# A change to a kernel

A Trainium2 kernel in raw Bass. Each change is traced through the code before it is run; then its result is given, and at the end why.

## The inputs

From the reference program:

~~~python
kernel_name = 'mk_gnn_preln_d2_gnn_r64_dba9a5'
~~~

The reference program's inputs, by name, type and shape:

~~~text
x: float32 [100000, 16]
src: int32 [50000]
dst: int32 [50000]
edge_attr_16: float32 [50000, 16]
edge_attr_8: float32 [50000, 8]
L0_gnn_W1: float32 [8, 64]
L0_gnn_b1: float32 [64]
L0_gnn_W2: float32 [64, 256]
L0_gnn_b2: float32 [256]
L0_gnn_root: float32 [16, 16]
L0_gnn_bias: float32 [16]
L0_gnn_ln_w: float32 [16]
L0_gnn_ln_b: float32 [16]
L1_gnn_W_msg: float32 [16, 256]
L1_gnn_b_msg: float32 [256]
L1_gnn_W_attn: float32 [16, 256]
L1_gnn_b_attn: float32 [256]
~~~

## The kernel

This version passes the check below. Parts that the changes do not touch are left out, as marked.

~~~python
from contextlib import ExitStack
import concourse.bass as bass
from concourse import mybir
F32 = mybir.dt.float32
I32 = mybir.dt.int32
BF16 = mybir.dt.bfloat16
ALU = mybir.AluOpType
ACT = mybir.ActivationFunctionType
X = mybir.AxisListType.X
N = 100000
E = 50000
C = 16
P = 125
T = E // P
CT = 8
CE = CT * P
NCH = T // CT
NP = N // P
NS = NP // NCH
W = C * C
HID = 64
K8 = 8
ENDS = 2 * T
EP = 100
EG = ENDS // EP
SPLITC = E // 8 // (NCH // 2)
NB = 10
NN = NP // NB
EPS = 1e-5
SKIP = float(1 << 20)
BIG = 3.0e38
LINKS1 = 52
STEPS = NCH * 4
class Chain:
    def __init__(self, sem):
        self.sem, self.count, self.loop = sem, 0, None
    def next(self):
        self.count += 1
        if self.loop is None:
            return self.count
        i, first, per = self.loop
        return i * per + (self.count - first * per)
    def enter(self, i, first, per):
        self.loop = (i, first, per)
        self.start = self.count
    def leave(self, times):
        per = self.loop[2]
        assert self.count - self.start == per, (self.count, self.start, per)
        self.count = self.start + times * per
        self.loop = None
def gnn_kernel(nc, x, src_cols, dst, dst_cols, ends, end_cols, ea16T, ea8T, W1, b1, W2, b2, root, bias, ln_w, ln_b,
               Wm, bm, Wa, ba, ident, fold, out, part=2):
    agg_tab = nc.dram_tensor("agg_tab", [N, C + 1], F32, kind="Internal").ap()
    ft_tab = nc.dram_tensor("ft_tab", [N, C], F32, kind="Internal").ap()
    x1_tab = nc.dram_tensor("x1_tab", [N, C], F32, kind="Internal").ap()
    stack_tab = nc.dram_tensor("stack_tab", [6 * C, E], BF16, kind="Internal").ap()
    flag_tab = nc.dram_tensor("flag_tab", [E], F32, kind="Internal").ap()
    row_tab = nc.dram_tensor("row_tab", [4, T, 2, W], F32, kind="Internal").ap()
    with ExitStack() as ctx:
        def sb(name, shape, dt=F32):
            return ctx.enter_context(nc.sbuf_tensor(name, shape, dt))
        def sem(name):
            return ctx.enter_context(nc.semaphore(name))
        def sem2(name):
            return [sem(f"{name}_even"), sem(f"{name}_odd")]
        hb = sb("hb", [P, NP * C])
        ident_sb = sb("ident_sb", [128, 128])
        fold_sb = sb("fold_sb", [128, C])
        w1_sb = sb("w1_sb", [K8, HID])
        b1_sb = sb("b1_sb", [HID, 1])
        w2_sb = sb("w2_sb", [HID + 1, W])
        root_sb = sb("root_sb", [128, 128])
        bias_row = sb("bias_row", [1, 128])
        ones_row = sb("ones_row", [1, P])
        lnw_sb = sb("lnw_sb", [P, C])
        lnb_sb = sb("lnb_sb", [P, C])
        wf_sb = sb("wf_sb", [C + 1, 2 * W])
        wres = sb("wres", [C + 1, 2 * W])
        wpart = sb("wpart", [C + 1, 3, 2 * W], BF16)
        wstack = sb("wstack", [6 * C + 3, 2 * W], BF16)
# ... lines 81 to 86 left out
        ARENA = 27400
        arena = sb("arena", [128, ARENA])
        place = [0]
        def carve(rows, cols, dt=F32):
            words = cols if dt != BF16 else cols // 2
            a = arena[0:rows, place[0]:place[0] + words]
            place[0] += words
            assert place[0] <= ARENA, place[0]
            return a if dt == F32 else a.bitcast(dt)
        rr = carve(P, NP * C)
        base = place[0]
        xin = [carve(P, (CT + NS) * C).rearrange("p (t c) -> p t c", c=C) for _ in range(2)]
        hx = carve(P, (CT + NS) * C).rearrange("p (t c) -> p t c", c=C)
        sq = carve(P, (CT + NS) * C).rearrange("p (t c) -> p t c", c=C)
        st = carve(P, 4 * (CT + NS)).rearrange("p (k t) -> p k t", k=4)
        src0 = [carve(P, CT, I32) for _ in range(2)]
        ea8 = [carve(K8, CE) for _ in range(2)]
        dstb = [carve(P, CE, I32) for _ in range(2)]
        hid = [carve(HID + 1, CE) for _ in range(2)]
# ... lines 106 to 113 left out
        spr = carve(128, SPLITC)
        spb = carve(128, 3 * SPLITC, BF16).rearrange("p (k n) -> p k n", k=3)
        end_seg = carve(EP, EG * (C + 1)).rearrange("p (g c) -> p g c", g=EG)
        top0 = place[0]
        place[0] = 0
        d_i = carve(P, T, I32)
        d_next = carve(P, T, I32)
# ... lines 121 to 157 left out
        MT = [carve(P, 2 * W).rearrange("p (t w) -> p t w", t=2) for _ in range(2)]
# ... lines 159 to 179 left out
        bank = [ctx.enter_context(nc.psum_tensor(f"bank{i}", [128, 512], F32)) for i in range(8)]
        s_const = sem("s_const")
        s_dload = sem("s_dload")
        s_zero = sem("s_zero")
        s_zeroed = sem("s_zeroed")
# ... lines 185 to 187 left out
        s_root0 = sem("s_root0")
        s_ones = sem("s_ones")
        s_pad = sem("s_pad")
        s_wsplit = sem("s_wsplit")
        s_wstack = sem("s_wstack")
        s_dve = sem("s_dve")
        s_act = sem("s_act")
        s_cols = sem("s_cols")
        l0_in = sem2("l0_in")
        l0_got = sem2("l0_got")
        l0_z = sem("l0_z")
        l0_h = sem("l0_h")
        l0_w = sem("l0_w")
        l0_prod = sem("l0_prod")
        l0_hx = sem("l0_hx")
        l0_ht = sem("l0_ht")
        l0_htc = sem("l0_htc")
        l0_root = sem("l0_root")
        l0_rootc = sem("l0_rootc")
        l0_msg = sem("l0_msg")
        l0_seg = sem("l0_seg")
        l0_segc = sem("l0_segc")
# ... lines 210 to 269 left out
        def wait_pos(eng, s, value):
            if not (isinstance(value, int) and value <= 0):
                eng.wait_ge(s, value)
        def valid(i, k):
            return not isinstance(i, int) or 0 <= 8 * i + k < STEPS
        def run_slots(eng, slot, chain=None, links=0):
            turns = STEPS // 8
            for k in range(16):
# ... lines 278 to 289 left out
        def both(a):
            return a.rearrange("p (t w) -> p t w", t=2)
        block = ctx.enter_context(nc.Block())
        def bcast_rows(ap, rows, cols):
            return ap.rearrange("(a n) -> a n", a=1).broadcast_to([rows, cols])
        x_part = x.rearrange("(p n) c -> p (n c)", p=P)
        @block.sync
        def _(sp):
            def load(i, b):
                c = 2 * i + b
                if not (isinstance(i, int) and i == 0):
                    sp.wait_ge(l0_msg, c - 1)
                    sp.wait_ge(l0_seg, c - 1)
                sp.dma_start(src0[b], src_cols[:, bass.ds(c * CT, CT)]).then_inc(l0_in[b], 16)
                sp.dma_start(ea8[b], ea8T[:, bass.ds(c * CE, CE)]).then_inc(l0_in[b], 16)
                sp.dma_start(dstb[b], bcast_rows(dst[bass.ds(c * CE, CE)], P, CE)).then_inc(l0_in[b], 16)
                sp.dma_start(xin[b][:, CT:, :].rearrange("p t c -> p (t c)"),
                             x_part[:, bass.ds(c * NS * C, NS * C)]).then_inc(l0_in[b], 16)
                if b == 1:
                    if not (isinstance(i, int) and i == 0):
                        sp.wait_ge(sp_done, i)
                    sp.dma_start(spx, ea16T.rearrange("c (b n) -> (c b) n", b=8)[:, bass.ds(i * SPLITC, SPLITC)]
                                 ).then_inc(sp_in, 16)
# ... lines 313 to 318 left out
            ):
                sp.dma_start(dst_ap, src_ap).then_inc(s_dload, 16)
            sp.wait_ge(s_pad, 1)
            sp.dma_start(d_next[0:P - 1, :], dst_cols[1:P, :]).then_inc(s_dload, 16)
            for dst_ap, src_ap in (
                (ident_sb[:, :], ident), (fold_sb[:, :], fold), (w1_sb[:, :], W1),
                (b1_sb[:, :], b1.rearrange("(h a) -> h a", a=1)), (w2_sb[0:HID, :], W2),
                (w2_sb[HID:HID + 1, :], b2.rearrange("(a n) -> a n", a=1)),
                (lnw_sb[:, :], bcast_rows(ln_w, P, C)), (lnb_sb[:, :], bcast_rows(ln_b, P, C)),
                (wf_sb[0:C, 0:W], Wm), (wf_sb[0:C, W:2 * W], Wa),
                (wf_sb[C:C + 1, 0:W], bm.rearrange("(a n) -> a n", a=1)),
                (wf_sb[C:C + 1, W:2 * W], ba.rearrange("(a n) -> a n", a=1)),
            ):
                sp.dma_start(dst_ap, src_ap).then_inc(s_const, 16)
            sp.wait_ge(s_root0, 1)
            for n in range(8):
                sp.dma_start(root_sb[n * C:(n + 1) * C, n * C:(n + 1) * C], root).then_inc(s_const, 16)
                sp.dma_start(bias_row[0:1, n * C:(n + 1) * C], bias.rearrange("(a n) -> a n", a=1)).then_inc(s_const, 16)
            load(0, 1)
            with sp.Fori(1, NCH // 2) as i:
                load(i, 0)
                load(i, 1)
            sp.wait_ge(l0_put[0], 128 * (NCH // 2))
            sp.wait_ge(l0_put[1], 128 * (NCH // 2))
            sp.wait_ge(l0_end, 16 * EG)
            sp.wait_ge(l0_rootc, NCH)
            sp.wait_ge(sp_out, 96 * (NCH // 2))
            for k in range(NB):
                if k >= 2:
# ... lines 348 to 357 left out
            def load1(i, k):
                c, b = 2 * i + k // 4, (k % 8) // 4
                wait_pos(sp, l1_A, 8 * (c - 1))
                sp.sem_inc(l1_sp, 1)
                wait_pos(sp, l1_M, 4 * (c - 1))
                sp.sem_inc(l1_sp, 1)
                sp.dma_start(stk[b][0:6 * C, :], stack_tab[:, bass.ds(c * CE, CE)]).then_inc(l1_in[b], 16)
                sp.dma_start(flg[b], bcast_rows(flag_tab[bass.ds(c * CE, CE)], 128, CE)).then_inc(l1_in[b], 16)
                sp.dma_start(dsb[b], bcast_rows(dst[bass.ds(c * CE, CE)], P, CE)).then_inc(l1_in[b], 16)
            def load_idx(i, k):
                c, b = 2 * i + k // 4, (k % 8) // 4
                wait_pos(sp, l1_pre, c - 1)
                sp.sem_inc(l1_sp, 1)
                sp.dma_start(src1[b], src_cols[:, bass.ds(c * CT, CT)]).then_inc(l1_idx[b], 16)
            def rows_of(m, i, k):
                return row_tab[m, bass.ds(16 * i + 2 * k, 2), :, :].rearrange("t q w -> q t w")
# ... lines 374 to 403 left out
            for m in range(4):
                sp.dma_start(rows4[m], row_tab[m, :, :, :].rearrange("t q w -> (t q) w")
                             .rearrange("(g p) w -> p g w", p=EP)).then_inc(b_in, 16)
            sp.wait_ge(l1_put[0], 128 * (NCH // 2))
            sp.wait_ge(l1_put[1], 128 * (NCH // 2))
            sp.wait_ge(b_put, 16 * EG)
            for k in range(NB + 2):
# ... lines 411 to 423 left out
        def _(pool):
            pool.memset(root_sb[:, :], 0.0).then_inc(s_root0, 1)
            pool.memset(zero, 0.0).then_inc(s_zero, 1)
            def gather(i, b):
                pool.wait_ge(l0_in[b], 64 * (i + 1))
                pool.sem_inc(l0_gate, 1)
                for t in range(CT):
                    pool.indirect_dma_start(out=xin[b][:, t, :], out_offset=None, in_=x,
                                            in_offset=bass.IndirectOffsetOnAxis(ap=src0[b][:, t:t + 1], axis=0)
                                            ).then_inc(l0_got[b], 16)
            def scatter(i, b):
                pool.wait_ge(l0_segc, 2 * i + b + 1)
                pool.wait_ge(l0_sc, 2 * i + b + 1)
                pool.sem_inc(l0_gate, 1)
                for t in range(CT):
                    pool.indirect_dma_start(out=agg_tab, out_offset=bass.IndirectOffsetOnAxis(ap=sc0[b][:, t:t + 1], axis=0),
                                            in_=segs[b][:, t, :], in_offset=None,
                                            bounds_check=N - 1, oob_is_err=False).then_inc(l0_put[b], 16)
            gather(0, 0)
            gather(0, 1)
            pool.wait_ge(s_zeroed, 128)
            with pool.Fori(1, NCH // 2) as i:
                gather(i, 0)
                scatter(i - 1, 0)
# ... lines 448 to 450 left out
            scatter(NCH // 2 - 1, 1)
            pool.wait_ge(l0_runc, 1)
            for g in range(EG):
                pool.indirect_dma_start(out=agg_tab, out_offset=bass.IndirectOffsetOnAxis(ap=idx_e[:, g:g + 1], axis=0),
                                        in_=end_seg[:, g, :], in_offset=None,
                                        bounds_check=N - 1, oob_is_err=False).then_inc(l0_end, 16)
            for k in range(NB):
                pool.wait_ge(n_silu, k + 1)
                pool.wait_ge(n_in[k % 2], 32 * (k // 2 + 1))
                pool.tensor_tensor(hb[:, k * NN * C:(k + 1) * NN * C], ns[0].rearrange("p n c -> p (n c)"),
                                   xn[k % 2].rearrange("p n c -> p (n c)"), ALU.add).then_inc(n_x1, 1)
            if part == 1:
                return
            pool.wait_ge(s_zeroed_ft, 128)
            pool.wait_ge(n_out, 16 * NB)
            def gather1(i, d):
                b = d % 2
                pool.wait_ge(l1_idx[b], 16 * (i + d // 2 + 1))
                wait_pos(pool, l1_pre, 2 * i + d - 1)
                pool.sem_inc(l1_gate, 1)
                for t in range(CT):
                    pool.indirect_dma_start(out=rows1[b][:, t, :], out_offset=None, in_=x1_tab,
                                            in_offset=bass.IndirectOffsetOnAxis(ap=src1[b][:, t:t + 1], axis=0)
                                            ).then_inc(l1_got[b], 16)
            def scatter1(i, d):
                b = d % 2
                pool.wait_ge(l1_Fc, 2 * i + d + 1)
                pool.wait_ge(l1_sc, 2 * i + d + 1)
                pool.sem_inc(l1_gate, 1)
                for t in range(CT):
                    pool.indirect_dma_start(out=ft_tab, out_offset=bass.IndirectOffsetOnAxis(ap=sc1[b][:, t:t + 1], axis=0),
                                            in_=fts[b][:, t, :], in_offset=None,
                                            bounds_check=N - 1, oob_is_err=False).then_inc(l1_put[b], 16)
            for c in range(3):
                gather1(0, c)
# ... lines 486 to 491 left out
            for c in range(NCH - 4, NCH):
                scatter1(0, c)
            pool.wait_ge(b_fc, 1)
            for g in range(EG):
                pool.indirect_dma_start(out=ft_tab, out_offset=bass.IndirectOffsetOnAxis(ap=idx_e[:, g:g + 1], axis=0),
                                        in_=end_ft[:, g, :], in_offset=None,
                                        bounds_check=N - 1, oob_is_err=False).then_inc(b_put, 16)
        @block.tensor
        def _(pe):
            pe.wait_ge(s_const, 16 * 28)
            pe.wait_ge(s_ones, 1)
            def weights(i, b, s):
                c = 2 * i + b
                if not (isinstance(i, int) and i == 0 and b == 0 and s < 2):
                    pe.wait_ge(l0_prod, 4 * c + s - 1)
                for k in range(2):
                    t = 2 * s + k
                    ins = pe.matmul(bank[s % 2][0:P, k * W:(k + 1) * W], hid[b][:, t * P:(t + 1) * P], w2_sb[:, :],
                                    start=True, stop=True)
                ins.then_inc(l0_w, 1)
            def chunk(i, b):
                c = 2 * i + b
                pe.wait_ge(l0_in[b], 64 * (i + 1))
                if not (isinstance(i, int) and i == 0 and b == 0):
                    pe.wait_ge(l0_h, c)
                for k in range(2):
                    ins = pe.matmul(bank[2 + k][0:HID, 0:CE // 2], w1_sb[:, :], ea8[b][:, k * CE // 2:(k + 1) * CE // 2],
                                    start=True, stop=True)
                ins.then_inc(l0_z, 1)
                pe.wait_ge(l0_h, c + 1)
                weights(i, b, 0)
                weights(i, b, 1)
                pe.wait_ge(l0_hx, c + 1)
                if not (isinstance(i, int) and i == 0 and b == 0):
                    pe.wait_ge(l0_htc, c)
                for g in range(2):
                    ins = pe.transpose(bank[4][:, g * 128:g * 128 + P],
                                       hx[:, CT + 8 * g:CT + 8 * g + 8, :].rearrange("p t c -> p (t c)"),
                                       ident_sb[0:P, 0:P])
                ins.then_inc(l0_ht, 1)
                weights(i, b, 2)
                weights(i, b, 3)
                pe.wait_ge(l0_htc, c + 1)
                if not (isinstance(i, int) and i == 0 and b == 0):
                    pe.wait_ge(l0_rootc, c)
                for g in range(2):
                    pe.matmul(bank[5][0:P, g * 128:(g + 1) * 128], hT[:, g, :], root_sb[:, :], start=True, stop=False)
                    ins = pe.matmul(bank[5][0:P, g * 128:(g + 1) * 128], ones_row[:, :], bias_row[:, :],
                                    start=False, stop=True)
                ins.then_inc(l0_root, 1)
                pe.wait_ge(l0_msg, c + 1)
                if not (isinstance(i, int) and i == 0 and b == 0):
                    pe.wait_ge(l0_segc, c)
                for t in range(CT):
                    pe.matmul(bank[6][0:P, t * (C + 1):(t + 1) * (C + 1)], S0[b][:, t, :], msg[b][:, t, :],
                              start=True, stop=True)
                    ins = pe.matmul(bank[7][0:C + 1, 2 * t:2 * t + 2], msg[b][:, t, :], S0[b][:, t, 0:P:P - 1],
                                    start=True, stop=True)
                ins.then_inc(l0_seg, 1)
            chunk(0, 0)
            chunk(0, 1)
            with pe.Fori(1, NCH // 2) as i:
                chunk(i, 0)
                chunk(i, 1)
            pe.wait_ge(l0_run, 1)
            for g in range(EG):
                ins = pe.transpose(bank[6][0:EP, g * (C + 1):(g + 1) * (C + 1)], bound0[:, g * EP:(g + 1) * EP],
                                   ident_sb[0:C + 1, 0:C + 1])
            ins.then_inc(l0_runT, 1)
            if part == 1:
                return
            pe.wait_ge(s_wstack, 16 * 9)
            pe.wait_ge(l1_ones, 1)
            pe.wait_ge(l0_runc, 1)
            def edge_weights(i, k):
                b, s = (k % 8) // 4, k % 4
                n = 8 * i + k
                if s == 0:
                    if isinstance(i, int):
                        pe.wait_ge(l1_in[b], 48 * (n // 8 + 1))
                    else:
                        pe.wait_ge(l1_in[b], 48 * (i + k // 8 + 1))
                for t in range(2):
                    wait_pos(pe, l1_e, 2 * n + t - 1)
                    pe.matmul(bank[t][0:P, :], stk[b][:, (2 * s + t) * P:(2 * s + t + 1) * P], wstack[:, :],
                              start=True, stop=True).then_inc(l1_A, 1)
            def slot(i, k):
                if valid(i, k):
# ... lines 580 to 630 left out
            pe.wait_ge(b_row, 2)
            pe.wait_ge(l1_Fc, NCH)
            for j in range(12):
                m, h, r = j // 4, j // 2 % 2, j % 2
# ... lines 635 to 647 left out
        def _(act):
            def clear(tab, w, zeroed):
                eighth = NP * w // 8
                for k in range(8):
                    act.dma_start(tab.rearrange("(p n) c -> p (n c)", p=P)[:, k * eighth:(k + 1) * eighth],
                                  zero[:, 0:eighth]).then_inc(zeroed, 16)
            act.wait_ge(s_zero, 1)
            act.wait_ge(s_dload, 16 * 8)
            clear(agg_tab, C + 1, s_zeroed)
            act.wait_ge(s_flag, 1)
            act.dma_start(flag_tab.rearrange("(p n) -> p n", p=100), dq).then_inc(s_flagst, 16)
            act.wait_ge(s_wsplit, 1)
            for j, k in enumerate((0, 1, 0, 1, 2, 0)):
                act.dma_start(wstack[j * C:(j + 1) * C, :], wpart[0:C, k, :]).then_inc(s_wstack, 16)
            for k in range(3):
                act.dma_start(wstack[6 * C + k:6 * C + k + 1, :], wpart[C:C + 1, k, :]).then_inc(s_wstack, 16)
            act.wait_ge(s_const, 16 * 28)
            act.wait_ge(s_cols, 1)
            act.wait_ge(s_flagst, 16)
            def chunk(i, b):
                c = 2 * i + b
                act.wait_ge(l0_z, c + 1)
                if not (isinstance(i, int) and i == 0):
                    act.wait_ge(l0_w, 4 * (c - 1))
                z = [bank[2 + k][0:HID, 0:CE // 2] for k in range(2)]
                for k in range(2):
                    ins = nc.scalar.activation(hid[b][0:HID, k * CE // 2:(k + 1) * CE // 2], z[k], ACT.Silu,
                                               bias=b1_sb[:, 0:1])
                ins.then_inc(l0_h, 1)
                act.wait_ge(l0_ht, c + 1)
                if not (isinstance(i, int) and i == 0 and b == 0):
                    act.wait_ge(l0_root, c)
                nc.scalar.activation(hT, bank[4][:, 0:256].rearrange("p (g e) -> p g e", g=2)[:, :, 0:P],
                                     ACT.Copy).then_inc(l0_htc, 1)
                act.wait_ge(l0_root, c + 1)
                nc.scalar.activation(rr[:, bass.ds(c * NS * C, NS * C)], bank[5][0:P, 0:NS * C],
                                     ACT.Copy).then_inc(l0_rootc, 1)
                act.wait_ge(l0_seg, c + 1)
                if not (isinstance(i, int) and i == 0):
                    act.wait_ge(l0_put[b], 128 * i)
                nc.scalar.activation(bound0[:, bass.ds(c * 2 * CT, 2 * CT)], bank[7][0:C + 1, 0:2 * CT], ACT.Copy)
                nc.scalar.activation(segs[b].rearrange("p t c -> p (t c)"), bank[6][0:P, 0:CT * (C + 1)],
                                     ACT.Copy).then_inc(l0_segc, 1)
                if b == 1:
                    act.wait_ge(sp_done, i + 1)
                    for j, k in enumerate((0, 0, 1, 1, 0, 2)):
                        act.dma_start(stack_tab[j * C:(j + 1) * C, :].rearrange("c (b n) -> (c b) n", b=8)
                                      [:, bass.ds(i * SPLITC, SPLITC)], spb[:, k, :]).then_inc(sp_out, 16)
            chunk(0, 0)
            chunk(0, 1)
            clear(ft_tab, C, s_zeroed_ft)
            with act.Fori(1, NCH // 2) as i:
                chunk(i, 0)
                chunk(i, 1)
            act.wait_ge(l0_runT, 1)
            nc.scalar.activation(end_seg.rearrange("p g c -> p (g c)"), bank[6][0:EP, 0:EG * (C + 1)],
                                 ACT.Copy).then_inc(l0_runc, 1)
            for k in range(NB):
# ... lines 706 to 708 left out
                if k:
                    act.wait_ge(n_x1, k)
                nc.scalar.activation(ns[0], nz[k % 2], ACT.Silu).then_inc(n_silu, 1)
                if k:
                    act.dma_start(x1_tab.rearrange("(p n) c -> p (n c)", p=P)[:, (k - 1) * NN * C:k * NN * C],
# ... lines 714 to 777 left out
        def _(dve):
            ch = Chain(s_dve)
            V = nc.vector
            def link(ins):
                ins.then_inc(s_dve, 1)
                dve.wait_ge(s_dve, ch.next())
            def rstd(y, v, t, total):
                link(V.tensor_scalar(v, total, 1.0 / C, EPS, ALU.mult, ALU.add))
                link(V.tensor_scalar(y.bitcast(I32), v.bitcast(I32), -0.5, 1597463007.0, ALU.mult, ALU.add))
                for _ in range(3):
                    link(V.scalar_tensor_tensor(t, y, -0.5, v, ALU.mult, ALU.mult))
                    link(V.tensor_tensor(t, t, y, ALU.mult))
                    link(V.scalar_tensor_tensor(y, t, 1.5, y, ALU.add, ALU.mult))
            def wide(a, rows):
                return a.rearrange("p (n a) -> p n a", a=1).broadcast_to([P, rows, C])
            V.memset(d_next, -1).then_inc(s_pad, 1)
# ... lines 794 to 796 left out
            V.memset(ones_row[:, :], 1.0).then_inc(s_ones, 1)
            dve.wait_ge(s_dload, 16 * 8)
            link(V.tensor_copy(c1, d_i))
            link(V.tensor_copy(col_f[:, :, 0, :], c1.rearrange("p (c t) -> p c t", t=CT)))
# ... lines 801 to 821 left out
                                 ALU.is_equal))
            link(V.tensor_scalar(dq, dq, 2.0, -1.0, ALU.mult, ALU.add))
            V.tensor_scalar(dq, dq, BIG, None, ALU.mult).then_inc(s_flag, 1)
            dve.wait_ge(s_const, 16 * 28)
            link(V.tensor_copy(wpart[:, 0, :], wf_sb[:, :]))
            link(V.tensor_tensor(wres[:, :], wf_sb[:, :], wpart[:, 0, :], ALU.subtract))
            link(V.tensor_copy(wpart[:, 1, :], wres[:, :]))
            link(V.tensor_tensor(wres[:, :], wres[:, :], wpart[:, 1, :], ALU.subtract))
            V.tensor_copy(wpart[:, 2, :], wres[:, :]).then_inc(s_wsplit, 1)
            V.memset(sc0[0], 0).then_inc(s_cols, 1)
            R = CT + NS
            def layernorm(xi, b_c):
                tot, v, y, t = (st[:, k, :] for k in range(4))
                link(V.tensor_reduce(tot, xi, X, ALU.add))
                link(V.tensor_scalar(tot, tot, -1.0 / C, None, ALU.mult))
                link(V.tensor_tensor(xi, xi, wide(tot, R), ALU.add))
                link(V.tensor_tensor(sq, xi, xi, ALU.mult))
                link(V.tensor_reduce(tot, sq, X, ALU.add))
                rstd(y, v, t, tot)
                link(V.tensor_tensor(sq, xi, wide(y, R), ALU.mult))
            def chunk(i, b):
                c = 2 * i + b
                dve.wait_ge(l0_got[b], 128 * (i + 1))
                dve.wait_ge(l0_in[b], 64 * (i + 1))
                layernorm(xin[b], c)
                if not (isinstance(i, int) and i == 0 and b == 0):
                    dve.wait_ge(l0_ht, c)
                ins = V.tensor_scalar(hx, sq, 0.0, None, ALU.max)
                ins.then_inc(l0_hx, 1)
                dve.wait_ge(l0_hx, c + 1)
                V.tensor_tensor(hb[:, bass.ds(c * NS * C, NS * C)].rearrange("p (n c) -> p n c", c=C), hx[:, CT:, :],
                                lnb_sb[:, :].rearrange("p (a c) -> p a c", a=1).broadcast_to([P, NS, C]), ALU.add)
                link(V.tensor_copy(dc0, col_f[:, bass.ds(c, 1), 0, :].rearrange("p a t -> p (a t)")))
                if not (isinstance(i, int) and i == 0):
                    dve.wait_ge(l0_seg, c - 1)
                V.tensor_tensor(S0[b], dstb[b].rearrange("p (t e) -> p t e", e=P),
                                dc0.rearrange("p (t a) -> p t a", a=1).broadcast_to([P, CT, P]), ALU.is_equal)
                for s in range(4):
                    dve.wait_ge(l0_w, 4 * c + s + 1)
                    V.tensor_tensor(prod[s % 2].rearrange("p (r o) -> p r o", o=C),
                                    bank[s % 2][0:P, :].rearrange("p (r o) -> p r o", o=C),
                                    hx[:, 2 * s:2 * s + 2, :].rearrange("p t (c a) -> p (t c) a", a=1)
                                    .broadcast_to([P, 2 * C, C]), ALU.mult).then_inc(l0_prod, 1)
                    dve.wait_ge(l0_prod, 4 * c + s + 1)
                    ins = V.tensor_reduce(msg[b][:, 2 * s:2 * s + 2, 0:C],
                                          prod[s % 2].rearrange("p (t i o) -> p t o i", t=2, i=C), X, ALU.add)
                ins.then_inc(l0_msg, 1)
                if not (isinstance(i, int) and i == 0):
                    dve.wait_ge(l0_put[b], 128 * i)
                V.tensor_copy(sc0[b], col_i[:, bass.ds(c, 1), :].rearrange("p a t -> p (a t)")).then_inc(l0_sc, 1)
                if b == 1:
                    dve.wait_ge(sp_in, 16 * (i + 1))
                    if not (isinstance(i, int) and i == 0):
                        dve.wait_ge(sp_out, 96 * i)
                    link(V.tensor_copy(spb[:, 0, :], spx))
                    link(V.tensor_tensor(spr, spx, spb[:, 0, :], ALU.subtract))
                    link(V.tensor_copy(spb[:, 1, :], spr))
                    link(V.tensor_tensor(spr, spr, spb[:, 1, :], ALU.subtract))
                    V.tensor_copy(spb[:, 2, :], spr).then_inc(sp_done, 1)
            before = ch.count
            chunk(0, 0)
            chunk(0, 1)
            per = ch.count - before
            with dve.Fori(1, NCH // 2) as i:
                ch.enter(i, 1, per)
                chunk(i, 0)
                chunk(i, 1)
            ch.leave(NCH // 2 - 1)
            dve.wait_ge(l0_segc, NCH)
            link(V.tensor_tensor(bound0[:, :], bound0[:, :], live_e[0:C + 1, :], ALU.mult))
            V.tensor_tensor_scan(bound0[:, :], same_e[0:C + 1, :], bound0[:, :], 0.0, ALU.mult, ALU.add
                                 ).then_inc(l0_run, 1)
            for k in range(NB):
# ... lines 895 to 903 left out
                link(V.tensor_scalar(tot, tot, -1.0 / C, None, ALU.mult))
                V.tensor_tensor(nt, nt, wide(tot, NN), ALU.add).then_inc(n_sq, 1)
                dve.wait_ge(n_sqd, k + 1)
                link(V.tensor_reduce(tot, nq, X, ALU.add))
# ... lines 908 to 913 left out
                V.tensor_tensor(z, nt, hb[:, k * NN * C:(k + 1) * NN * C].rearrange("p (n c) -> p n c", c=C),
                                ALU.add).then_inc(n_z, 1)
                dve.wait_ge(n_z, k + 1)
            if part == 1:
# ... lines 918 to 922 left out
            def prelude(i, b):
# ... lines 924 to 934 left out
                wait_pos(dve, l1_L, c - 1)
                V.tensor_scalar(h1[b], sq1, 0.0, None, ALU.max).then_inc(l1_pre, 1)
                link(V.tensor_copy(dc1[b], col_f[:, bass.ds(c, 1), :, :].rearrange("p a k t -> p (a k) t")))
            def same_segment(i, b):
                c = 2 * i + b
                wait_pos(dve, l1_F, 4 * (c - 1))
                V.tensor_tensor(Sm[b], dsb[b].rearrange("p (t e) -> p t e", e=P),
                                dc1[b][:, 0, :].rearrange("p (t a) -> p t a", a=1).broadcast_to([P, CT, P]),
                                ALU.is_equal).then_inc(l1_S, 1)
            def slot(i, k):
                if valid(i, k) and k % 4 == 0:
                    prelude(i, k // 4)
                if valid(i, k):
                    n, b, s = 8 * i + k, k // 4, k % 4
                    wait_pos(dve, l1_rowd[k % 2], 16 * (n - 6 - k % 2))
                    for t in range(2):
                        dve.wait_ge(l1_A, 2 * n + t + 1)
                        V.tensor_tensor(En[k % 8][:, t, :, :].rearrange("p m (i o) -> p m i o", o=C),
                                        bank[t][0:P, :].rearrange("p (m i o) -> p m i o", m=2, o=C),
                                        h1[b][:, 2 * s + t, :].rearrange("p (m i o) -> p m i o", m=1, o=1)
                                        .broadcast_to([P, 2, C, C]), ALU.mult).then_inc(l1_e, 1)
                if valid(i, k) and k % 4 == 1:
                    same_segment(i, k // 4)
                if k % 4 == 1 and valid(i, k - 9):
                    c, b = 2 * i + (k - 9) // 4, ((k - 9) % 8) // 4
                    wait_pos(dve, l1_put[b], 128 * (i + (k - 9) // 8))
                    V.tensor_copy(sc1[b], col_i[:, bass.ds(c, 1), :].rearrange("p a t -> p (a t)")).then_inc(l1_sc, 1)
                if valid(i, k - 1):
                    n, b, s, q = 8 * i + k - 1, ((k - 1) % 8) // 4, (k - 1) % 4, (k - 1) % 2
# ... lines 964 to 969 left out
                if valid(i, k - 4):
# ... lines 971 to 974 left out
                    link(V.tensor_tensor(wv[q], at, En[(k - 4) % 8][:, :, 0, :], ALU.mult))
                    V.tensor_reduce(vr[q], wv[q].rearrange("p t (i o) -> p t o i", i=C), X, ALU.add).then_inc(l1_w, 1)
                if valid(i, k - 2):
                    n, q = 8 * i + k - 2, k % 2
# ... lines 979 to 981 left out
                    V.tensor_tensor(dd[q], En[(k - 2) % 8][:, :, 1, :], both(bank[4][0:P, :]),
                                    ALU.subtract).then_inc(l1_d, 1)
            run_slots(dve, slot, ch, LINKS1)
            dve.wait_ge(b_in, 64)
            V.tensor_tensor(rows4[0], rows4[0], rows4[1], ALU.subtract).then_inc(b_row, 1)
            dve.wait_ge(b_Tc, 12)
            dve.wait_ge(l1_Fc, NCH)
            V.tensor_scalar(bm_nf, live_e[:, :], 2.0, -1.0, ALU.mult, ALU.add)
            link(V.tensor_scalar(bm_sf, same_e[:, :], 2.0, -1.0, ALU.mult, ALU.add))
# ... lines 991 to 1010 left out
            for k in range(NB):
                dve.wait_ge(f_in[k % 3], 16 * (k // 3 + 1))
                V.tensor_tensor(fin[k % 3], fin[k % 3], hb[:, k * NN * C:(k + 1) * NN * C], ALU.add).then_inc(f_sum, 1)
_OUTS = [((N, C), 'float32')]
PART = 2
def kernel(**inputs):
# ... lines 1017 to 1024 left out
    sent = {
# ... lines 1026 to 1033 left out
        "fold": _np.tile(_np.eye(C, dtype=_np.float32), (8, 1)),
    }
    arrays, args = {}, []
    for name, value in sent.items():
        value = _np.ascontiguousarray(value)
        arrays[f"in_{name}_dram"] = value
        args.append(nc.dram_tensor(f"in_{name}_dram", value.shape, _mybir.dt.from_np(value.dtype),
                                   kind="ExternalInput").ap())
    for i, (shape, dtype) in enumerate(_OUTS):
        args.append(nc.dram_tensor(f"out_{i}_dram", shape, _mybir.dt.from_np(_np.dtype(dtype)),
# ... lines 1044 to 1048 left out
~~~

## The check

Each version is built for the chip and then run in the instruction-level simulator with its race detector on. The run must end, and the outputs must be finite and agree with the reference within bounds. A version can fail by a data race, a semaphore race, a deadlock, NaN or inf, wrong values, a read of memory that it has not written, or a refusal by the build. The simulator fills memory that was never written with NaN and refuses most reads of bytes that still belong to an earlier tile. The race detector takes semaphore waits and drains, with what follows from them, as order. Queue order serves between TensorE's matmuls and transposes, except in the row-tile case below; on another engine it does not order a compute instruction's write after an earlier compute instruction's read, whatever the distance. It also counts as data races, when nothing orders them, two engines on one PSUM bank and 32-partition quadrant, reads included; two matmuls from different row tiles of one tiling mode into one bank and quadrant; and two Pool instructions in which different Q7 cores both read or both write the same 16 partitions, the cores being counted from each operand's start partition. A wait on an engine's compute instruction covers its earlier compute instructions. Most reads of SBUF or PSUM bytes last written under another tensor's name are refused, padding included.

## Change 1, to the kernel above

~~~diff
--- before.py
+++ after.py
@@ -114,6 +114,7 @@
         spr = carve(128, SPLITC)
         spb = carve(128, 3 * SPLITC, BF16).rearrange("p (k n) -> p k n", k=3)
         end_seg = carve(EP, EG * (C + 1)).rearrange("p (g c) -> p g c", g=EG)
+        cen = carve(128, C)
         top0 = place[0]
         place[0] = 0
         d_i = carve(P, T, I32)
@@ -193,6 +194,10 @@
         s_dve = sem("s_dve")
         s_act = sem("s_act")
         s_cols = sem("s_cols")
+        s_rootl = sem("s_rootl")
+        s_rootok = sem("s_rootok")
+        s_wf = sem("s_wf")
+        l0_x = sem2("l0_x")
         l0_in = sem2("l0_in")
         l0_got = sem2("l0_got")
         l0_z = sem("l0_z")
@@ -298,13 +303,15 @@
             def load(i, b):
                 c = 2 * i + b
                 if not (isinstance(i, int) and i == 0):
+                    sp.wait_ge(l0_hx, c - 1)
+                sp.dma_start(src0[b], src_cols[:, bass.ds(c * CT, CT)]).then_inc(l0_x[b], 16)
+                sp.dma_start(xin[b][:, CT:, :].rearrange("p t c -> p (t c)"),
+                             x_part[:, bass.ds(c * NS * C, NS * C)]).then_inc(l0_x[b], 16)
+                if not (isinstance(i, int) and i == 0):
                     sp.wait_ge(l0_msg, c - 1)
-                    sp.wait_ge(l0_seg, c - 1)
-                sp.dma_start(src0[b], src_cols[:, bass.ds(c * CT, CT)]).then_inc(l0_in[b], 16)
+                    sp.wait_ge(l0_z, c - 1)
                 sp.dma_start(ea8[b], ea8T[:, bass.ds(c * CE, CE)]).then_inc(l0_in[b], 16)
                 sp.dma_start(dstb[b], bcast_rows(dst[bass.ds(c * CE, CE)], P, CE)).then_inc(l0_in[b], 16)
-                sp.dma_start(xin[b][:, CT:, :].rearrange("p t c -> p (t c)"),
-                             x_part[:, bass.ds(c * NS * C, NS * C)]).then_inc(l0_in[b], 16)
                 if b == 1:
                     if not (isinstance(i, int) and i == 0):
                         sp.wait_ge(sp_done, i)
@@ -321,19 +328,11 @@
             sp.wait_ge(s_pad, 1)
             sp.dma_start(d_next[0:P - 1, :], dst_cols[1:P, :]).then_inc(s_dload, 16)
             for dst_ap, src_ap in (
-                (ident_sb[:, :], ident), (fold_sb[:, :], fold), (w1_sb[:, :], W1),
-                (b1_sb[:, :], b1.rearrange("(h a) -> h a", a=1)), (w2_sb[0:HID, :], W2),
-                (w2_sb[HID:HID + 1, :], b2.rearrange("(a n) -> a n", a=1)),
-                (lnw_sb[:, :], bcast_rows(ln_w, P, C)), (lnb_sb[:, :], bcast_rows(ln_b, P, C)),
-                (wf_sb[0:C, 0:W], Wm), (wf_sb[0:C, W:2 * W], Wa),
-                (wf_sb[C:C + 1, 0:W], bm.rearrange("(a n) -> a n", a=1)),
-                (wf_sb[C:C + 1, W:2 * W], ba.rearrange("(a n) -> a n", a=1)),
+                (w1_sb[:, :], W1), (b1_sb[:, :], b1.rearrange("(h a) -> h a", a=1)), (w2_sb[0:HID, :], W2),
+                (w2_sb[HID:HID + 1, :], b2.rearrange("(a n) -> a n", a=1)), (lnb_sb[:, :], bcast_rows(ln_b, P, C)),
+                (ident_sb[:, :], ident),
             ):
                 sp.dma_start(dst_ap, src_ap).then_inc(s_const, 16)
-            sp.wait_ge(s_root0, 1)
-            for n in range(8):
-                sp.dma_start(root_sb[n * C:(n + 1) * C, n * C:(n + 1) * C], root).then_inc(s_const, 16)
-                sp.dma_start(bias_row[0:1, n * C:(n + 1) * C], bias.rearrange("(a n) -> a n", a=1)).then_inc(s_const, 16)
             load(0, 1)
             with sp.Fori(1, NCH // 2) as i:
                 load(i, 0)
@@ -425,13 +424,14 @@
             pool.memset(root_sb[:, :], 0.0).then_inc(s_root0, 1)
             pool.memset(zero, 0.0).then_inc(s_zero, 1)
             def gather(i, b):
-                pool.wait_ge(l0_in[b], 64 * (i + 1))
+                pool.wait_ge(l0_x[b], 32 * (i + 1))
                 pool.sem_inc(l0_gate, 1)
                 for t in range(CT):
                     pool.indirect_dma_start(out=xin[b][:, t, :], out_offset=None, in_=x,
                                             in_offset=bass.IndirectOffsetOnAxis(ap=src0[b][:, t:t + 1], axis=0)
                                             ).then_inc(l0_got[b], 16)
             def scatter(i, b):
+                pool.wait_ge(s_zeroed, 128)
                 pool.wait_ge(l0_segc, 2 * i + b + 1)
                 pool.wait_ge(l0_sc, 2 * i + b + 1)
                 pool.sem_inc(l0_gate, 1)
@@ -441,7 +441,6 @@
                                             bounds_check=N - 1, oob_is_err=False).then_inc(l0_put[b], 16)
             gather(0, 0)
             gather(0, 1)
-            pool.wait_ge(s_zeroed, 128)
             with pool.Fori(1, NCH // 2) as i:
                 gather(i, 0)
                 scatter(i - 1, 0)
@@ -498,7 +497,7 @@
                                         bounds_check=N - 1, oob_is_err=False).then_inc(b_put, 16)
         @block.tensor
         def _(pe):
-            pe.wait_ge(s_const, 16 * 28)
+            pe.wait_ge(s_const, 16 * 6)
             pe.wait_ge(s_ones, 1)
             def weights(i, b, s):
                 c = 2 * i + b
@@ -509,50 +508,56 @@
                     ins = pe.matmul(bank[s % 2][0:P, k * W:(k + 1) * W], hid[b][:, t * P:(t + 1) * P], w2_sb[:, :],
                                     start=True, stop=True)
                 ins.then_inc(l0_w, 1)
-            def chunk(i, b):
-                c = 2 * i + b
-                pe.wait_ge(l0_in[b], 64 * (i + 1))
-                if not (isinstance(i, int) and i == 0 and b == 0):
-                    pe.wait_ge(l0_h, c)
+            def hidden(i, d):
+                b, c = d % 2, 2 * i + d
+                pe.wait_ge(l0_in[b], 32 * (i + d // 2 + 1))
+                wait_pos(pe, l0_h, c)
                 for k in range(2):
                     ins = pe.matmul(bank[2 + k][0:HID, 0:CE // 2], w1_sb[:, :], ea8[b][:, k * CE // 2:(k + 1) * CE // 2],
                                     start=True, stop=True)
                 ins.then_inc(l0_z, 1)
+            def chunk(i, b, last=False):
+                c = 2 * i + b
                 pe.wait_ge(l0_h, c + 1)
-                weights(i, b, 0)
-                weights(i, b, 1)
+                if b == 0 and isinstance(i, int) and i == 0:
+                    pe.wait_ge(s_rootok, 1)
+                for s in range(3):
+                    weights(i, b, s)
                 pe.wait_ge(l0_hx, c + 1)
-                if not (isinstance(i, int) and i == 0 and b == 0):
-                    pe.wait_ge(l0_htc, c)
+                wait_pos(pe, l0_htc, c)
                 for g in range(2):
                     ins = pe.transpose(bank[4][:, g * 128:g * 128 + P],
                                        hx[:, CT + 8 * g:CT + 8 * g + 8, :].rearrange("p t c -> p (t c)"),
                                        ident_sb[0:P, 0:P])
                 ins.then_inc(l0_ht, 1)
-                weights(i, b, 2)
                 weights(i, b, 3)
+                if not last:
+                    hidden(i, b + 1)
                 pe.wait_ge(l0_htc, c + 1)
-                if not (isinstance(i, int) and i == 0 and b == 0):
-                    pe.wait_ge(l0_rootc, c)
+                wait_pos(pe, l0_rootc, c)
+                if b == 0 and isinstance(i, int) and i == 0:
+                    pe.wait_ge(s_rootok, 3)
                 for g in range(2):
                     pe.matmul(bank[5][0:P, g * 128:(g + 1) * 128], hT[:, g, :], root_sb[:, :], start=True, stop=False)
                     ins = pe.matmul(bank[5][0:P, g * 128:(g + 1) * 128], ones_row[:, :], bias_row[:, :],
                                     start=False, stop=True)
                 ins.then_inc(l0_root, 1)
                 pe.wait_ge(l0_msg, c + 1)
-                if not (isinstance(i, int) and i == 0 and b == 0):
-                    pe.wait_ge(l0_segc, c)
+                wait_pos(pe, l0_segc, c)
                 for t in range(CT):
                     pe.matmul(bank[6][0:P, t * (C + 1):(t + 1) * (C + 1)], S0[b][:, t, :], msg[b][:, t, :],
                               start=True, stop=True)
                     ins = pe.matmul(bank[7][0:C + 1, 2 * t:2 * t + 2], msg[b][:, t, :], S0[b][:, t, 0:P:P - 1],
                                     start=True, stop=True)
                 ins.then_inc(l0_seg, 1)
+            hidden(0, 0)
             chunk(0, 0)
             chunk(0, 1)
-            with pe.Fori(1, NCH // 2) as i:
+            with pe.Fori(1, NCH // 2 - 1) as i:
                 chunk(i, 0)
                 chunk(i, 1)
+            chunk(NCH // 2 - 1, 0)
+            chunk(NCH // 2 - 1, 1, last=True)
             pe.wait_ge(l0_run, 1)
             for g in range(EG):
                 ins = pe.transpose(bank[6][0:EP, g * (C + 1):(g + 1) * (C + 1)], bound0[:, g * EP:(g + 1) * EP],
@@ -651,34 +656,40 @@
                 for k in range(8):
                     act.dma_start(tab.rearrange("(p n) c -> p (n c)", p=P)[:, k * eighth:(k + 1) * eighth],
                                   zero[:, 0:eighth]).then_inc(zeroed, 16)
+            act.wait_ge(s_root0, 1)
+            for n in range(8):
+                act.dma_start(root_sb[n * C:(n + 1) * C, n * C:(n + 1) * C], root).then_inc(s_rootl, 16)
+            act.dma_start(bias_row[0:1, :].rearrange("a (n c) -> a n c", c=C),
+                          bias.rearrange("(a b n) -> a b n", a=1, b=1).broadcast_to([1, 8, C])).then_inc(s_rootl, 16)
             act.wait_ge(s_zero, 1)
-            act.wait_ge(s_dload, 16 * 8)
             clear(agg_tab, C + 1, s_zeroed)
+            for dst_ap, src_ap in (
+                (lnw_sb[:, :], bcast_rows(ln_w, P, C)), (fold_sb[:, :], fold), (wf_sb[0:C, 0:W], Wm),
+                (wf_sb[0:C, W:2 * W], Wa), (wf_sb[C:C + 1, 0:W], bm.rearrange("(a n) -> a n", a=1)),
+                (wf_sb[C:C + 1, W:2 * W], ba.rearrange("(a n) -> a n", a=1)),
+            ):
+                act.dma_start(dst_ap, src_ap).then_inc(s_wf, 16)
             act.wait_ge(s_flag, 1)
             act.dma_start(flag_tab.rearrange("(p n) -> p n", p=100), dq).then_inc(s_flagst, 16)
-            act.wait_ge(s_wsplit, 1)
-            for j, k in enumerate((0, 1, 0, 1, 2, 0)):
-                act.dma_start(wstack[j * C:(j + 1) * C, :], wpart[0:C, k, :]).then_inc(s_wstack, 16)
-            for k in range(3):
-                act.dma_start(wstack[6 * C + k:6 * C + k + 1, :], wpart[C:C + 1, k, :]).then_inc(s_wstack, 16)
-            act.wait_ge(s_const, 16 * 28)
+            act.wait_ge(s_const, 16 * 6)
             act.wait_ge(s_cols, 1)
             act.wait_ge(s_flagst, 16)
-            def chunk(i, b):
+            def hidden(i, d):
+                b, c = d % 2, 2 * i + d
+                act.wait_ge(l0_z, c + 1)
+                wait_pos(act, l0_w, 4 * (c - 1))
+                for k in range(2):
+                    ins = nc.scalar.activation(hid[b][0:HID, k * CE // 2:(k + 1) * CE // 2],
+                                               bank[2 + k][0:HID, 0:CE // 2], ACT.Silu, bias=b1_sb[:, 0:1])
+                ins.then_inc(l0_h, 1)
+            def chunk(i, b, last=False):
                 c = 2 * i + b
-                act.wait_ge(l0_z, c + 1)
-                if not (isinstance(i, int) and i == 0):
-                    act.wait_ge(l0_w, 4 * (c - 1))
-                z = [bank[2 + k][0:HID, 0:CE // 2] for k in range(2)]
-                for k in range(2):
-                    ins = nc.scalar.activation(hid[b][0:HID, k * CE // 2:(k + 1) * CE // 2], z[k], ACT.Silu,
-                                               bias=b1_sb[:, 0:1])
-                ins.then_inc(l0_h, 1)
                 act.wait_ge(l0_ht, c + 1)
-                if not (isinstance(i, int) and i == 0 and b == 0):
-                    act.wait_ge(l0_root, c)
+                wait_pos(act, l0_root, c)
                 nc.scalar.activation(hT, bank[4][:, 0:256].rearrange("p (g e) -> p g e", g=2)[:, :, 0:P],
                                      ACT.Copy).then_inc(l0_htc, 1)
+                if not last:
+                    hidden(i, b + 1)
                 act.wait_ge(l0_root, c + 1)
                 nc.scalar.activation(rr[:, bass.ds(c * NS * C, NS * C)], bank[5][0:P, 0:NS * C],
                                      ACT.Copy).then_inc(l0_rootc, 1)
@@ -693,12 +704,20 @@
                     for j, k in enumerate((0, 0, 1, 1, 0, 2)):
                         act.dma_start(stack_tab[j * C:(j + 1) * C, :].rearrange("c (b n) -> (c b) n", b=8)
                                       [:, bass.ds(i * SPLITC, SPLITC)], spb[:, k, :]).then_inc(sp_out, 16)
+            hidden(0, 0)
             chunk(0, 0)
             chunk(0, 1)
             clear(ft_tab, C, s_zeroed_ft)
-            with act.Fori(1, NCH // 2) as i:
+            act.wait_ge(s_wsplit, 1)
+            for j, k in enumerate((0, 1, 0, 1, 2, 0)):
+                act.dma_start(wstack[j * C:(j + 1) * C, :], wpart[0:C, k, :]).then_inc(s_wstack, 16)
+            for k in range(3):
+                act.dma_start(wstack[6 * C + k:6 * C + k + 1, :], wpart[C:C + 1, k, :]).then_inc(s_wstack, 16)
+            with act.Fori(1, NCH // 2 - 1) as i:
                 chunk(i, 0)
                 chunk(i, 1)
+            chunk(NCH // 2 - 1, 0)
+            chunk(NCH // 2 - 1, 1, last=True)
             act.wait_ge(l0_runT, 1)
             nc.scalar.activation(end_seg.rearrange("p g c -> p (g c)"), bank[6][0:EP, 0:EG * (C + 1)],
                                  ACT.Copy).then_inc(l0_runc, 1)
@@ -822,38 +841,42 @@
                                  ALU.is_equal))
             link(V.tensor_scalar(dq, dq, 2.0, -1.0, ALU.mult, ALU.add))
             V.tensor_scalar(dq, dq, BIG, None, ALU.mult).then_inc(s_flag, 1)
-            dve.wait_ge(s_const, 16 * 28)
-            link(V.tensor_copy(wpart[:, 0, :], wf_sb[:, :]))
-            link(V.tensor_tensor(wres[:, :], wf_sb[:, :], wpart[:, 0, :], ALU.subtract))
-            link(V.tensor_copy(wpart[:, 1, :], wres[:, :]))
-            link(V.tensor_tensor(wres[:, :], wres[:, :], wpart[:, 1, :], ALU.subtract))
-            V.tensor_copy(wpart[:, 2, :], wres[:, :]).then_inc(s_wsplit, 1)
             V.memset(sc0[0], 0).then_inc(s_cols, 1)
+            def centre(a, rows, groups, done):
+                m = cen[0:rows, 0:groups]
+                a3 = a.rearrange("p (g o) -> p g o", o=C)
+                link(V.tensor_reduce(m, a3, X, ALU.add))
+                V.scalar_tensor_tensor(a3, m.rearrange("p (g a) -> p g a", a=1).broadcast_to([rows, groups, C]),
+                                       -1.0 / C, a3, ALU.mult, ALU.add).then_inc(done, 1)
+            dve.wait_ge(s_const, 16 * 6)
+            centre(w2_sb[:, :], HID + 1, C, s_rootok)
+            dve.wait_ge(s_rootl, 16 * 9)
+            centre(root_sb[:, :], 128, 8, s_rootok)
+            centre(bias_row[:, :], 1, 8, s_rootok)
             R = CT + NS
-            def layernorm(xi, b_c):
+            def layernorm(xi):
                 tot, v, y, t = (st[:, k, :] for k in range(4))
                 link(V.tensor_reduce(tot, xi, X, ALU.add))
-                link(V.tensor_scalar(tot, tot, -1.0 / C, None, ALU.mult))
-                link(V.tensor_tensor(xi, xi, wide(tot, R), ALU.add))
+                link(V.scalar_tensor_tensor(xi, wide(tot, R), -1.0 / C, xi, ALU.mult, ALU.add))
                 link(V.tensor_tensor(sq, xi, xi, ALU.mult))
                 link(V.tensor_reduce(tot, sq, X, ALU.add))
                 rstd(y, v, t, tot)
-                link(V.tensor_tensor(sq, xi, wide(y, R), ALU.mult))
+                return y
             def chunk(i, b):
                 c = 2 * i + b
                 dve.wait_ge(l0_got[b], 128 * (i + 1))
-                dve.wait_ge(l0_in[b], 64 * (i + 1))
-                layernorm(xin[b], c)
+                dve.wait_ge(l0_x[b], 32 * (i + 1))
+                y = layernorm(xin[b])
                 if not (isinstance(i, int) and i == 0 and b == 0):
                     dve.wait_ge(l0_ht, c)
-                ins = V.tensor_scalar(hx, sq, 0.0, None, ALU.max)
-                ins.then_inc(l0_hx, 1)
+                V.scalar_tensor_tensor(hx, xin[b], 0.0, wide(y, R), ALU.max, ALU.mult).then_inc(l0_hx, 1)
                 dve.wait_ge(l0_hx, c + 1)
                 V.tensor_tensor(hb[:, bass.ds(c * NS * C, NS * C)].rearrange("p (n c) -> p n c", c=C), hx[:, CT:, :],
                                 lnb_sb[:, :].rearrange("p (a c) -> p a c", a=1).broadcast_to([P, NS, C]), ALU.add)
                 link(V.tensor_copy(dc0, col_f[:, bass.ds(c, 1), 0, :].rearrange("p a t -> p (a t)")))
                 if not (isinstance(i, int) and i == 0):
                     dve.wait_ge(l0_seg, c - 1)
+                dve.wait_ge(l0_in[b], 32 * (i + 1))
                 V.tensor_tensor(S0[b], dstb[b].rearrange("p (t e) -> p t e", e=P),
                                 dc0.rearrange("p (t a) -> p t a", a=1).broadcast_to([P, CT, P]), ALU.is_equal)
                 for s in range(4):
@@ -882,6 +905,12 @@
             chunk(0, 0)
             chunk(0, 1)
             per = ch.count - before
+            dve.wait_ge(s_wf, 16 * 6)
+            link(V.tensor_copy(wpart[:, 0, :], wf_sb[:, :]))
+            link(V.tensor_tensor(wres[:, :], wf_sb[:, :], wpart[:, 0, :], ALU.subtract))
+            link(V.tensor_copy(wpart[:, 1, :], wres[:, :]))
+            link(V.tensor_tensor(wres[:, :], wres[:, :], wpart[:, 1, :], ALU.subtract))
+            V.tensor_copy(wpart[:, 2, :], wres[:, :]).then_inc(s_wsplit, 1)
             with dve.Fori(1, NCH // 2) as i:
                 ch.enter(i, 1, per)
                 chunk(i, 0)
~~~

### Trace

1. Hunks in order.
- New `cen = carve(128, C)` in the arena.
- New semaphores `s_rootl`, `s_rootok`, `s_wf`, `l0_x[2]`.
- `load`: `src0` and `xin` loads count on `l0_x` behind `l0_hx`; `ea8` and `dstb` on `l0_in` behind `l0_msg`, `l0_z`; the `l0_seg` wait goes.
- SP constants drop to 6 DMAs; root and bias loads leave SP.
- Pool: `gather` waits on `l0_x`; the `s_zeroed` wait moves into `scatter`.
- PE: `s_const` 96; `hidden` split off and run one chunk ahead; `s_rootok` waits; last trip peeled.
- ACT: root and bias loads (`s_rootl`), six loads (`s_wf`), `s_dload` wait removed, `wstack` DMAs moved, `hidden` split, last trip peeled.
- DVE: new `centre` on `w2_sb`, `root_sb`, `bias_row`; `layernorm` fused; `hx` from one instruction; `l0_in` wait moved; `wpart` split moved after `per` is taken.

2. `cen` and its first use. `centre` issues two DVE instructions:
`link(V.tensor_reduce(m, a3, X, ALU.add))` writes `m`, and the link makes DVE wait for it.
`V.scalar_tensor_tensor(a3, m..., -1.0 / C, a3, ...).then_inc(done, 1)` reads `m` and increments `s_rootok`. It has no link.
The three calls use:
- `w2_sb`: `cen[0:65, 0:16]`
- `root_sb`: `cen[0:128, 0:8]`
- `bias_row`: `cen[0:1, 0:8]`
The reduce writes each `m` before its read, so no unwritten bytes are read.

3. Is call 2's write of `cen` ordered after call 1's read? DVE runs: reduce 1, wait `s_dve`, stt 1 (reads `cen[0:65, 0:16]`, `s_rootok` becomes 1), `dve.wait_ge(s_rootl, 16 * 9)`, reduce 2 (writes `cen[0:128, 0:8]`). The overlap is partitions 0 to 64, columns 0 to 7. The only wait between is on `s_rootl`. It is raised by ACT-issued DMAs whose sole earlier wait is `act.wait_ge(s_root0, 1)`, from the Pool memset. Nothing in that chain comes from stt 1. The link on reduce 2 comes after the write and so cannot order it. DVE never waits on `s_rootok`; only PE does. The check states that on an engine other than TensorE queue order does not order a write after an earlier read, whatever the distance. This is an unordered write after read on `cen`.

4. Calls 2 and 3: stt 2 reads `cen[0:128, 0:8]`; the very next DVE instruction, reduce 3, writes `cen[0:1, 0:8]`. No wait of any kind stands between them. The same hazard occurs a second time, on partition 0, and does not depend on timing.

5. `s_rootok` values. Three increments, all from DVE instructions. PE waits for 1 before `weights` (needs the centred `w2_sb`) and for 3 before the root matmuls. Value 1 needs stt 1; value 3 needs all three. `root_sb` is written by the Pool memset, then the DMAs after `s_root0`, then read by DVE after `s_rootl` 144 = 9 DMAs × 16. The count agrees, so this closes.

6. `s_const`: six DMAs give 96, and PE, ACT and DVE each wait for 96. `lnb_sb` is among the six and DVE waits before chunk 0. `s_wf`: six DMAs, 96, DVE waits 96 before reading `wf_sb`. The readers of `lnw_sb` and `fold_sb` lie in left-out lines; DVE is past its `s_wf` wait by then, and PE reaches layer 1 through `s_wstack`, which follows `s_wsplit`, which follows `s_wf`.

7. `load` for c = 2 (i = 1, b = 0). `l0_hx >= 1` means `hx` of chunk 0 is done. That instruction is now the last reader of `xin[0]` and covers the earlier DVE reads. The gathers of chunk 0 that read `src0[0]` finished before it, since DVE waited `l0_got[0] >= 128`. `l0_msg >= 1` covers the `S0` compare that reads `dstb[0]`; `l0_z >= 1` covers the `hidden` matmuls of chunk 0 that read `ea8[0]`. Each of `l0_x` and `l0_in` gets 32 per trip; for c = 2 Pool and DVE wait `l0_x[0] >= 64`, matching. The gather into `xin[b][:, t, :]` follows `l0_x`, hence `l0_hx`, so its overwrite is ordered too.

8. PE `hidden(i, d)`. From `chunk(0, 1)`, d = 2: b = 0, c = 2, wait `l0_in[0] >= 32 * (0 + 1 + 1) = 64`, the second load on slot 0. `l0_h >= 2` means ACT has read banks 2 and 3 for chunk 1. Can it block for ever? Load c = 2 needs `l0_hx >= 1`, `l0_msg >= 1`, `l0_z >= 1`, all from chunk 0, whose `weights(0, 0, 3)` was issued earlier. No cycle. With NCH = 50, loop trips 1 to 23 and peeled i = 24 give chunks up to 49; `last=True` stops `hidden` at c = 49, so `l0_z` and `l0_h` end at 50.

9. PE `weights` now runs s = 0, 1, 2 before the transpose. s = 2 waits `l0_prod >= 4c + 1`, the DVE product for s = 0, which needs `l0_w >= 4c + 1` (issued) and `hx` of chunk c, which needs `l0_ht >= c`, issued in chunk c − 1. It proceeds. The next `hx` write waits `l0_ht >= c`, and the last product read of `hx` is covered by `dve.wait_ge(l0_prod, 4c + 4)`.

10. ACT `hidden(i, b + 1)` writes `hid` of chunk c' = c + 1 after `l0_w >= 4(c' − 1)`, when chunk c' − 2, the previous user of that slot, has finished its four weights groups. ACT order is `hT` copy, `hidden`, then `l0_root`; PE order is transpose, `hidden`, root after `l0_htc`. The two agree and use banks 4, 2/3, 5 in turn under those waits.

11. Chain count. `per` is taken before the four new links of the `wpart` split, so `ch.count` at `enter` is S + 4. In the loop the wait value is `i * per + count − per`, which for i = 1 equals `count` and so includes the 4. `leave` checks `count − start == per`, which holds. ACT waits `s_wsplit` after its chunk 1; DVE reaches the split after its own chunk 1, which needs `sp_in` and nothing from later ACT work.

12. Removed `act.wait_ge(s_dload, 16 * 8)` before `clear`. The clear reads `zero` and writes DRAM; the place of `zero` is in left-out lines and is not judged. `scatter` still waits `s_zeroed` 128 before every write of `agg_tab`.

13. Values. `max(x, 0) * y` equals `max(x * y, 0)` for positive `y`. Centring the weights over the 16 outputs only cancels if a mean subtraction follows; the node stage still subtracts `tot`, and the rest is left out. All `centre` operands are fp32 SBUF starting at partition 0, and `cen` adds 16 words.

14. Weighing. Steps 3 and 4 show writes to `cen` that no wait orders after the preceding read on DVE. They occur in the prologue, before chunk 0 on DVE, on every schedule. No deadlock or miscount was found ahead of them, and any value error would show only at the end. The forecast is a data race on `cen` at the second `centre` call.

Verdict before the run: it fails with a data race (chance of passing: 5 in 100).

### Result

The version failed with a data race.

~~~text
RaceCondition: Single-core race (core 0)
WRITE(arena) without proper synchronization with prior op READ(arena) which is DVE instruction #31, but this WRITE is only synchronized with DVE instructions through #30.
Prior Instruction I-3955 : DVE TensorScalarPtr wait:S[s_dve]>=18 out=[dt.float32@w2_sb_set:[[256, 65], [1, 256]]] in=[dt.float32@arena_set+25301:[[27400, 65], [1, 16], [0, 16]], -0.0625, dt.float32@w2_sb_set:[[256, 65], [1, 256]]] op0=AluOpType.mult reverse0=False op1=AluOpType.add reverse1=False apply_transpose=False is_tensor_scalar_addr=False is_scalar_tensor_tensor=True is_tensor_tensor_scan=False negate_second_output=False  update:S[s_rootok]++1
Current Instruction I-3957 : DVE TensorReduce wait:S[s_rootl]>=144 out=[dt.float32@arena_set+25301:[[27400, 128], [1, 8]]] in=[dt.float32@root_sb_set:[[128, 128], [16, 8], [1, 16]]] op=AluOpType.add axis=AxisListType.X  update:S[s_dve]++1
~~~

## Trying a fix

Step 3 found it: I-3955 is its stt 1, waiting `s_dve` 18, reading `cen` at arena+25301 and raising `s_rootok`; I-3957 is reduce 2, held only by `s_rootl` 144. DVE #31 against #30 is that read. Step 4 names the twin, reduce 3; both need a DVE wait on `s_rootok`.

~~~diff
--- before.py
+++ after.py
@@ -852,5 +852,7 @@
             centre(w2_sb[:, :], HID + 1, C, s_rootok)
             dve.wait_ge(s_rootl, 16 * 9)
+            dve.wait_ge(s_rootok, 1)
             centre(root_sb[:, :], 128, 8, s_rootok)
+            dve.wait_ge(s_rootok, 2)
             centre(bias_row[:, :], 1, 8, s_rootok)
             R = CT + NS
~~~

The waits for 1 and 2 follow the instructions that raise `s_rootok` to those values, so reduces 2 and 3 start after the reads of `cen`. No count, `Chain` value or space total changes, and neither wait depends on another engine. The remaining risk is a fault that the early stop hid: the rearranged loads, the earlier `hidden`, or the removed `s_dload` wait where left-out lines place `zero`. The traced orders hold, which makes a pass likelier than not. Chance of passing: 76 in 100.

The patched version passed the check.

The pass confirms that the wait for 1 closes the reported pair; the wait for 2 was not tested alone, and the patched version was not run on a chip. The patch cures the fault. It gives up only the overlap of a reduce with the previous call's last instruction. The try says that both reduces "need a DVE wait on `s_rootok`"; separate columns of `cen` for each call would do as well. No printed line writes `cen` by name after the third call; whether a tile carved later shares its bytes rests on left-out lines.

## Why change 1 failed

The rule comes from the check: on an engine other than TensorE, queue order does not order a write after an earlier read. `cen` is new; in the kernel before the change, `layernorm` reused `tot` under `link`, which waits after each reader.

Harm on a chip is unsettled: the Trainium skill page "VectorE: DVE Perf Modes" measures stale same-engine reads after writes, a different case from a write after a read.

The trace in hindsight. One index in step 9 is off: the next `hx` write, in chunk c + 1, waits `l0_ht >= c + 1`, not `c`; the ordering it argues for stands. Step 3 decided the case. Step 4's second hazard is real by the same rule; the run stopped before it, and the patched version does not have it, since DVE waits for 2 before the third call.

Three steps rested on left-out lines: step 6 (readers of `lnw_sb` and `fold_sb`), step 12 (the place of `zero`) and step 13 (whether centring cancels). The patched version differs from the failing one only in the two waits around the second `centre` call, so its pass settles those doubts for the check, along with the counts of steps 7 to 11; it settles nothing about the chip.

To carry over. When a helper reuses one scratch buffer across calls on an engine other than TensorE, check that a drain or a wait on that engine puts the next call's first write after the last read; the wait may be on the reader's increment, on that of a later compute instruction of the engine, or on something that follows from either. An increment that only another engine waits on orders that write only if this engine then waits on something that follows from that wait.
